# A change to a kernel

A Trainium2 kernel in raw Bass. Each change is traced through the code before it is run; then its result is given, and at the end why.

## The inputs

From the reference program:

~~~python
kernel_name = 'mk_conv_attn_hybrid_d2_conv_nhwc256_r4_748602'
~~~

The reference program's inputs, by name, type and shape:

~~~text
x: float32 [8, 16, 16, 64]
L0_conv_om_kernel: float32 [3, 3, 64, 27]
L0_conv_om_bias: float32 [27]
L0_conv_kernel: float32 [576, 64]
L0_conv_bias: float32 [1, 1, 1, 64]
L1_attn_ln_gamma: float32 [64]
L1_attn_ln_beta: float32 [64]
L1_attn_f_in_proj_w: float32 [256, 64]
L1_attn_f_conv_w: float32 [128, 1, 4]
L1_attn_f_conv_b: float32 [128]
L1_attn_f_x_proj_w: float32 [48, 128]
L1_attn_f_dt_proj_w: float32 [128, 16]
L1_attn_f_dt_proj_b: float32 [128]
L1_attn_f_A_log: float32 [128, 16]
L1_attn_f_D: float32 [128]
L1_attn_f_out_proj_w: float32 [64, 128]
L1_attn_b_in_proj_w: float32 [256, 64]
L1_attn_b_conv_w: float32 [128, 1, 4]
L1_attn_b_conv_b: float32 [128]
L1_attn_b_x_proj_w: float32 [48, 128]
L1_attn_b_dt_proj_w: float32 [128, 16]
L1_attn_b_dt_proj_b: float32 [128]
L1_attn_b_A_log: float32 [128, 16]
L1_attn_b_D: float32 [128]
L1_attn_b_out_proj_w: float32 [64, 128]
L1_ffn_W_gat: float32 [64, 16]
L1_ffn_att_src: float32 [4, 4]
L1_ffn_att_dst: float32 [4, 4]
L1_ffn_b_gat: float32 [16]
L1_ffn_ln_gamma: float32 [16]
L1_ffn_ln_beta: float32 [16]
L1_ffn_W1: float32 [4, 64, 128]
L1_ffn_b1: float32 [4, 128]
L1_ffn_W2: float32 [4, 128, 64]
L1_ffn_b2: float32 [4, 64]
L1_ffn_edge_index: int32 [2, 262144]
~~~

## The kernel

This version passes the check below. Parts that the changes do not touch are left out, as marked.

~~~python
from contextlib import ExitStack
import concourse.bass as bass
from concourse import mybir
P = 128
BATCH, HEIGHT, WIDTH, C = 8, 16, 16, 64
SEQ = HEIGHT * WIDTH
T = BATCH * SEQ
NT = T // P
K2 = 9
OM = 3 * K2
OMW = 32
DI, DS, DTR, TAPS = 128, 16, 16, 4
SEQP = SEQ + 2 * (TAPS - 1)
HALF = T // 2
# ... lines 15 to 17 left out
HI, LO = 32, 64
# ... lines 19 to 27 left out
NO_KEY = -float(1 << 26)
CAP = 56
W = 56
# ... lines 31 to 41 stand in the diff
HEADS, EXP = 4, 4
HE = HEADS * EXP
ROW = HE + HEADS
# ... lines 45 to 51 left out
GROUP = 4
SLOTS = GROUP + 1
# ... lines 54 to 60 left out
AX = mybir.AxisListType.X
class Link:
    def __init__(self, eng, sem):
        self.eng, self.sem, self.n = eng, sem, 0
    def __call__(self, ins):
        self.go(ins)
        self.wait()
    def go(self, ins):
        self.n += 1
        ins.then_inc(self.sem, 1)
    def wait(self):
        self.eng.wait_ge(self.sem, self.n)
def program(nc, a, out):
    with ExitStack() as ctx:
        def sb(name, shape, dt=F32):
            return ctx.enter_context(nc.sbuf_tensor(name, shape, dt))
# ... lines 77 to 81 left out
        class Arena:
            def __init__(self, name, words):
                self.mem, self.words, self.top = sb(name, [P, words]), words, 0
            def __call__(self, n, dt=F32, parts=P):
                lo, words = self.top, n if dt != BF16 else (n + 1) // 2
                self.top += words
                assert self.top <= self.words, self.top
# ... lines 89 to 95 stand in the diff
        pl = sb("pl", [P, 1])
        pf = sb("pf", [P, 1])
        iota_y = sb("iota_y", [P, 2, K2 * HEIGHT])
        iota_x = sb("iota_x", [P, K2, WIDTH])
# ... lines 100 to 103 left out
        iota_j = sb("iota_j", [P, NPO])
        tiebreak = sb("tiebreak", [P, EXP, EXP])
        w_om2 = sb("w_om2", [P, 3, OMW])
# ... lines 107 to 113 stand in the diff
        xp_w = [sb(f"xp_w{d}", [P, 96]) for d in range(2)]
        xd_w = [sb(f"xd_w{d}", [DTR, DI]) for d in range(2)]
        dt_w = [sb(f"dt_w{d}", [P, DI]) for d in range(2)]
# ... lines 117 to 128 left out
        x_tok = sb("x_tok", [P, NT, C])
        st6 = sb("st6", [P, BATCH, 6])
        mv = sb("mv", [P, BATCH, 2])
# ... lines 132 to 135 left out
        msk = sb("msk", [P, NT, K2])
        lns = sb("lns", [P, 6, NT])
# ... lines 138 to 147 left out
        slot = sb("slot", [P, CAP])
# ... lines 149 to 155 left out
        hist_s = sb("hist_s", [P, LO])
# ... lines 157 to 162 left out
        atmp = sb("atmp", [P, NPO, HE])
# ... lines 164 to 168 left out
        acc = sb("acc", [P, HEADS, EXP, NPO])
        g1 = sb("g1", [P, HEADS, NPO])
# ... lines 171 to 178 stand in the diff
        att_blk = hr_words[0:HE, 2 * FOLD + 2 * C:2 * FOLD + 2 * C + HEADS]
        o_wt = [g4[:].rearrange("p h x j -> p (h x j)")[0:C, DI * d:DI * d + DI] for d in range(2)]
        at_words = atmp[:].rearrange("p j n -> p (j n)")
# ... lines 182 to 191 left out
        one_hi = ar(HI * HCH, BF16).rearrange("p (v e) -> p v e", v=HI)
        one_lo = ar(LO * HCH, BF16).rearrange("p (v e) -> p v e", v=LO)
        s_buf = [ar(K2 * SEQ).rearrange("p (k y x) -> p k y x", k=K2, x=WIDTH)]
        s_t = [ar(2 * K2 * P).rearrange("p (n q) -> p n q", n=2 * K2) for _ in range(2)]
        xk = [ar(2 * K2 * C).rearrange("p (t n) -> p t n", t=2) for _ in range(2)]
        wy = ar(NT * K2 * HEIGHT).rearrange("p (t k y) -> p t k y", t=NT, k=K2)
# ... lines 198 to 205 left out
        assert ar.top <= (HI + LO) * HCH // 2
# ... lines 207 to 212 left out
        look = ar(CAP * P, BF16).rearrange("p (c q) -> p c q", c=CAP)
# ... lines 214 to 216 left out
        assert ar.top <= (HI + LO) * HCH // 2
        ar.top = wy_end
        cw_b = [ar(TAPS * DI).rearrange("p (k c) -> p k c", k=TAPS) for _ in range(2)]
        om_t = s_t[1].rearrange("p n q -> p (n q)")[:, 0:TPQ * P]
# ... lines 221 to 269 left out
        xpad = br(BATCH * (HEIGHT + 2) * (WIDTH + 2)).rearrange("p (b y x) -> p b y x", b=BATCH, x=WIDTH + 2)
        xc = br(T, parts=C).rearrange("p (b q) -> p b q", b=BATCH)
        wx = br(NT * K2 * WIDTH).rearrange("p (t k x) -> p t k x", t=NT, k=K2)
        xn2 = wx.rearrange("p t k x -> p (t k x)")[:, 0:NT * 2 * C].rearrange("p (t r c) -> p t r c", t=NT, r=2)
        s2_at = br.top
        s_buf.append(br(K2 * SEQ).rearrange("p (k y x) -> p k y x", k=K2, x=WIDTH))
        s_rows = [b.rearrange("p k y x -> p k (y x)") for b in s_buf]
# ... lines 277 to 294 left out
        nb_t = br(ROW * WC_MAX)
        res_d = nc.dram_tensor("res_scratch", [T, C], F32).ap()
# ... lines 297 to 303 stand in the diff
            onehot_ready onehot_used hist_ready hist_out hist_back
            ln_var ln_std res_ready res_out res_back xn_ready xn2_ready xnt_psum xnt_ready taps_ready
# ... lines 306 to 317 left out
        def _(sp):
            x_tiles = a["x"].rearrange("(t p) c -> p t c", p=P)
            for r in range(2):
                sp.dma_start(x_dup[:, :, r, :], x_tiles).then_inc(s["xdup_in"], 16)
            om_k = a["om_kernel"].rearrange("(y x) c n -> x c y n", x=3)
            for r in range(2):
                sp.dma_start(w_om2[C * r:C * r + C, :, 0:OM], om_k[r]).then_inc(s["wconv_in"], 16)
# ... lines 325 to 331 stand in the diff
            for d, pre in enumerate(PRE):
                sp.dma_start(cw_b[d], a[pre + "conv_w"].to_broadcast([P, TAPS * DI])
                             .rearrange("p (k c) -> p k c", k=TAPS)).then_inc(s["cw_in"], 16)
                for r in range(2):
                    sp.dma_start(in_w[d][C * r:C * r + C, :], a[pre + "in_w"]).then_inc(s["cw_in"], 16)
            for d, pre in enumerate(PRE):
                sp.dma_start(vec[d][:], a[pre + "vec"]).then_inc(s["wmamba_in"], 16)
                sp.dma_start(xd_w[d][:], a[pre + "xd_w"]).then_inc(s["wmamba_in"], 16)
                for r in range(3):
                    sp.dma_start(xp_w[d][:, 32 * r:32 * r + 32], a[pre + "xp_w"][:, DTR:DTR + 2 * DS]).then_inc(s["wmamba_in"], 16)
                sp.dma_start(dp_w[d][:], a[pre + "dp_w"]).then_inc(s["wmamba_in"], 16)
                sp.dma_start(neg_a[d][:], a[pre + "a_log"]).then_inc(s["wmamba_in"], 16)
                sp.dma_start(o_w[d][:, 0:C], a[pre + "o_w"]).then_inc(s["wmamba_in"], 16)
            for r in range(2):
                sp.dma_start(gb[C * r:C * r + C, :], a["ln_gb"]).then_inc(s["gb_in"], 16)
            sp.dma_start(w_gat[:], a["w_gat"]).then_inc(s["wffn_in"], 16)
            for r in range(2):
                sp.dma_start(w1[C * r:C * r + C], a["w1"].rearrange("e c n -> c e n")).then_inc(s["wffn_in"], 16)
            sp.dma_start(b1[:], a["b1"]).then_inc(s["wffn_in"], 16)
            sp.dma_start(w2[:], a["w2"].rearrange("e h n -> h e n")).then_inc(s["wffn_in"], 16)
            sp.dma_start(b2[:], a["b2"].to_broadcast([96, EXP * C])).then_inc(s["wffn_in"], 16)
            sp.dma_start(att[:].rearrange("p a n -> p (a n)"), a["att"].to_broadcast([P, 2 * HE])).then_inc(s["att_in"], 16)
            sp.dma_start(rows16[:].rearrange("p a n -> p (a n)"), a["rows16"].to_broadcast([P, 3 * HE])).then_inc(s["att_in"], 16)
# ... lines 355 to 357 left out
            for g in range(NT // TPQ):
                sp.wait_ge(s["res_ready"], g + 1)
                sp.dma_start(res_d.rearrange("(t p) c -> p t c", p=P)[:, TPQ * g:TPQ * g + TPQ], x_tok[:, TPQ * g:TPQ * g + TPQ]).then_inc(s["res_out"], 16)
            sp.wait_ge(s["res_out"], 16 * (NT // TPQ))
            sp.wait_ge(s["xn_ready"], NT // TPQ)
            sp.dma_start(resb, res_d.rearrange("(p j) c -> p j c", p=P)).then_inc(s["res_back"], 16)
            sp.wait_ge(s["hist_ready"], 1)
            sp.dma_start(cnt_d.rearrange("g (h l) -> (g h) l", l=LO), hist_s[:]).then_inc(s["hist_out"], 16)
# ... lines 366 to 370 left out
            sp.dma_start(last[:], tab_d[LAST:T, :].to_broadcast([P, ROW])).then_inc(s["last_in"], 16)
# ... lines 372 to 380 left out
        def _(g):
            k = Link(g, s["pool_step"])
            k(g.memset(ident[:], 0.0))
            k(g.affine_select(out=ident[:], in_=ident[:], compare_op=ALU.not_equal, fill=1.0, base=0,
                              pattern=[[-1, P]], channel_multiplier=1))
# ... lines 386 to 392 stand in the diff
                              pattern=[[-2, P // 2], [0, 2]], channel_multiplier=1))
            k(g.affine_select(out=pv, in_=pv, compare_op=ALU.is_ge, fill=0.0, base=1,
# ... lines 395 to 397 left out
            for i2 in range(2):
                k(g.iota(iota_y[:, i2, :], pattern=[[1, 3], [0, 3], [-1, HEIGHT]], base=8 * i2 - 1, channel_multiplier=0,
                         allow_small_or_imprecise_dtypes=True))
            k(g.iota(iota_x[:], pattern=[[0, 3], [1, 3], [-1, WIDTH]], base=-1, channel_multiplier=0,
# ... lines 402 to 408 left out
            for part in range(3):
                k(g.affine_select(out=sel[:], in_=sel[:], compare_op=ALU.not_equal, fill=1.0, base=-32 * part,
                                  pattern=[[-1, 32]], channel_multiplier=1))
            k(g.memset(tiebreak[:], 1.0))
            g.affine_select(out=tiebreak[:], in_=tiebreak[:], compare_op=ALU.is_gt, fill=0.0, base=0,
                            pattern=[[1, EXP], [-1, EXP]], channel_multiplier=0).then_inc(s["const_ready"], 1)
# ... lines 415 to 421 left out
            def tap_weights(d):
                for r in range(2):
                    rr, tap = slice(C * r, C * r + C), (r if d == 0 else 1 - r)
# ... lines 425 to 440 stand in the diff
                    tap_weights(0)
                elif i == 5:
                    tap_weights(1)
                elif i == 7:
                    g.wait_ge(s["wmamba_in"], WMAMBA)
                    for d in range(2):
                        g.tensor_tensor(diag_d[d][:], ident[:], vec[d][:, 2:3].to_broadcast([P, P]), ALU.mult).then_inc(s["diag_ready"], 1)
                        g.wait_ge(s["diag_ready"], d + 1)
            for d in range(2):
                g.wait_ge(s["mid_ready"], d + 1)
                g.tensor_tensor(bc3[d][0:32, :], r1[0:32, :], bc3[d][0:32, :], ALU.subtract).then_inc(s["bc_ready"], 1)
# ... lines 452 to 477 left out
            with g.If(rounds > 0):
                g.wait_ge(s["tab_out"], 16)
                with g.Fori(0, rounds) as r:
                    with g.Fori(0, 8) as c:
# ... lines 482 to 485 left out
                        g.indirect_dma_start(out=left_row[:, 0:ROW], out_offset=None, in_=tab_d,
                                             in_offset=bass.IndirectOffsetOnAxis(ap=left_idx[:, 0:1], axis=0)).then_inc(s["left_row_in"], 16)
# ... lines 488 to 494 left out
                        g.dma_start(left_all.rearrange("p e r -> p (e r)"), left_d.to_broadcast([P, P * (ROW + 1)])).then_inc(s["left_in"], 16)
# ... lines 496 to 498 left out
            for w in range(W):
                g.indirect_dma_start(out=nb[:, w, :], out_offset=None, in_=tab_d,
                                     in_offset=bass.IndirectOffsetOnAxis(ap=src_idx[:, w:w + 1], axis=0)).then_inc(s[f"nb_in{sum(w >= x for x in W_AT[1:])}"], 16)
# ... lines 502 to 505 left out
            k(g.tensor_tensor(ev, ev, gate[:, jj].rearrange("p j e -> p (j e)").unsqueeze(2).to_broadcast([P, POOL_NODES * EXP, C]), ALU.mult))
# ... lines 507 to 510 left out
        def _(pe):
            pe.wait_ge(s["ident_ready"], 1)
            pe.wait_ge(s["xdup_in"], 32)
# ... lines 514 to 517 left out
            pe.wait_ge(s["const_ready"], 1)
            pe.wait_ge(s["stats_ready"], 1)
            pe.matmul(ps[:, 4, 0:2 * BATCH], pairmat[:], ms[:].rearrange("p b s -> p (b s)"), start=True, stop=True).then_inc(s["pair_ready"], 1)
            pe.wait_ge(s["wconv_in"], 96)
            def om_all():
                pe.wait_ge(s["ompad_ready"], 2)
                for ky in range(3):
                    for q in range(OMQ):
# ... lines 526 to 528 left out
                        pe.matmul(ps[OMW * q:OMW * q + OMW, 4, :], w_om2[:, ky, :], xpad[:, 2 * q:2 * q + 2, ky:ky + HEIGHT, 0:WIDTH],
                                  start=(ky == 0), stop=False, tile_position=(0, OMW * q))
                for ky in range(3):
                    for q in range(OMQ):
                        m = pe.matmul(ps[OMW * q:OMW * q + OMW, 4, :], w_om1[:, ky, :], xpad[0:C, 2 * q:2 * q + 2, ky:ky + HEIGHT, 2:2 + WIDTH],
                                      start=False, stop=(ky == 2), tile_position=(0, OMW * q))
                m.then_inc(s["omt_psum"], 1)
            def om_turn():
                pe.wait_ge(s["omt_ready"], 1)
                for i in range(TPQ):
                    m = pe.transpose(ps[:, 5, P * i:P * i + P], om_t[:, P * i:P * i + P], ident[:])
                m.then_inc(s["om_ready"], 1)
            def xk_part(n):
                b, tau, hf = n // 4, (n // 2) % 2, n % 2
                if n >= 1:
                    pe.wait_ge(s["xk_ready"], n)
                pe.matmul(ps[:, 7, 0:288], xc[:, b, P * tau:P * tau + P],
                          w_cv[:].rearrange("p k n -> p (k n)")[:, 288 * hf:288 * hf + 288], start=True, stop=True).then_inc(s["xk_psum"], 1)
            def conv_tail(i):
                b = i // 2
                pe.wait_ge(s["st_ready"], 3 * i + 3)
                pe.wait_ge(s["xk_ready"], 4 * b + 4)
                if i >= 2:
                    pe.wait_ge(s["t1_ready"], i - 1)
# ... lines 553 to 563 stand in the diff
                pe.wait_ge(s["hist_ready"], 1)
                for c in range(CAP):
                    m = pe.matmul(ps[:, 4, P:2 * P], tri[:], own1[:, c, :], start=(c == 0), stop=(c == CAP - 1))
# ... lines 567 to 573 left out
            def hist_chunk(ch):
                pe.wait_ge(s["onehot_ready"], ch + 1)
                for e in range(0, CHUNKS[ch][1], 4):
                    for q in range(4):
                        m = pe.matmul(ps[32 * q:32 * q + 32, 4, 0:LO], one_hi[:, :, e + q], one_lo[:, :, e + q],
                                      start=(ch == 0 and e == 0), stop=(ch == len(CHUNKS) - 1 and e == CHUNKS[ch][1] - 4),
# ... lines 580 to 584 left out
            for n in range(4):
                xk_part(n)
            for i in range(NT):
                pe.wait_ge(s["s_ready"], i + 1)
                pe.wait_ge(s["s2_ready"], i + 1)
                for q in range(3):
                    n = 3 * i + q
                    if n >= 2:
                        pe.wait_ge(s["st_ready"], n - 1)
                    for v in range(6):
                        t = 6 * q + v
# ... lines 596 to 603 stand in the diff
                    pe.wait_ge(s["fold_const"], 1)
                    pe.wait_ge(s["xk_ready"], 2 * NT)
                    pe.matmul(ps[0:HE, 7, 0:2 * C], w_gat[:], cent, start=True, stop=True).then_inc(s["fold_psum"], 1)
                    pe.matmul(ps[:, 7, 192:192 + HE], cent, w_gat[:], start=True, stop=True).then_inc(s["fold_psum"], 1)
                elif i == NT - 1:
# ... lines 609 to 616 left out
                if i < NT - 2:
                    xk_part(5 + 2 * i)
                if i in COUNT_AT:
                    hist_chunk(COUNT_AT.index(i))
                elif i == BASE_AT:
                    owners_before()
                elif i == TABLE_AT:
# ... lines 624 to 628 left out
            for i in range(NT):
                if i in (0, NT - TPQ):
                    pe.wait_ge(s["xn2_ready"], 1 + (i > 0))
                m = pe.transpose(ps[:, i // 4, (i % 4) * P:(i % 4) * P + P], xn2[:, i].rearrange("p r c -> p (r c)"), ident[:])
                if i in (NT - TPQ - 1, NT - 1):
                    m.then_inc(s["xnt_psum"], 1)
            pe.wait_ge(s["fold_ready"], 7)
            pe.wait_ge(s["wmamba_in"], WMAMBA)
# ... lines 637 to 696 left out
            def rows_c(d, hf, i0, slot):
                pe.wait_ge(s["c_ready"], slot + 1)
# ... lines 699 to 718 left out
            for blk in range(4):
# ... lines 720 to 730 left out
                with pe.Fori(0, DS // GROUP - 1) as it:
                    n, slot = it * GROUP + 16 * blk, it * SLOTS + (4 * blk + 1) * SLOTS
# ... lines 733 to 792 left out
            for n in range(2 * EXP):
# ... lines 794 to 796 left out
                for r in range(2):
                    rr = slice(C * r, C * r + C)
# ... lines 799 to 804 left out
        def _(act):
            f = act.activation
            k = Link(act, s["act_step"])
            act.wait_ge(s["var_ready"], 1)
            f(gnv[:, 1, :], gnv[:, 0, :], ACT.Sqrt).then_inc(s["std_ready"], 1)
            act.wait_ge(s["const_ready"], 1)
            act.wait_ge(s["gn_ready"], 1)
            for b in range(BATCH):
                f(xpad[C:P, b, 1:1 + HEIGHT, 0:WIDTH], ps[C:P, b // 2, (b % 2) * SEQ:(b % 2) * SEQ + SEQ].rearrange("p (y x) -> p y x", x=WIDTH),
                  ACT.Identity, scale=gnv[C:P, 1, b:b + 1], bias=gnv[C:P, 2, b:b + 1]).then_inc(s["xhat2_ready"], 1)
            act.wait_ge(s["xhat_ready"], BATCH)
            f(xc.rearrange("p b (y x) -> p b y x", x=WIDTH), xpad[0:C, :, 1:1 + HEIGHT, 1:1 + WIDTH], ACT.Copy).then_inc(s["xc_ready"], 1)
# ... lines 817 to 819 left out
            def hats(q):
                ii = slice(TPQ * q, TPQ * q + TPQ)
                act.wait_ge(s["off_ready"], q + 1)
                f(wx[:, ii], wx[:, ii], ACT.Abs, bias=pl[:]).then_inc(s["abs_step"], 1)
                f(wy[:, ii], wy[:, ii], ACT.Abs, bias=ph[:]).then_inc(s["abs_step"], 1)
                act.wait_ge(s["abs_step"], 2 * q + 1)
                f(wx[:, ii], wx[:, ii], ACT.Relu, scale=-1.0, bias=1.0)
                act.wait_ge(s["abs_step"], 2 * q + 2)
                f(wy[:, ii], wy[:, ii], ACT.Relu, scale=-1.0, bias=1.0)
                f(msk[:, ii], om[:, ii, 2 * K2:OM], ACT.Sigmoid).then_inc(s["hat_ready"], 1)
            def xk_copy(n):
                b, tau, hf = n // 4, (n // 2) % 2, n % 2
                act.wait_ge(s["xk_psum"], n + 1)
                if b >= 2:
                    act.wait_ge(s["conv_out"], 2 * b - 2)
                f(xk[b % 2][:, tau, 288 * hf:288 * hf + 288], ps[:, 7, 0:288], ACT.Copy).then_inc(s["xk_ready"], 1)
            def ln_root(n):
                sl = slice(TPQ * (n // 2), TPQ * (n // 2) + TPQ)
                act.wait_ge(s["ln_var"], n + 1)
# ... lines 839 to 845 stand in the diff
                for q in range(3):
# ... lines 847 to 856 stand in the diff
                    for r in range(2):
                        rr, at = slice(C * r, C * r + C), FOLD * r + C
# ... lines 859 to 861 left out
                if i < NT - 2:
                    xk_copy(5 + 2 * i)
                if i == NT - 2:
                    act.wait_ge(s["fold_psum"], 3)
                    for r in range(2):
                        rr, at = slice(C * r, C * r + C), FOLD * r + C + HE
                        f(fold[rr, at:at + HEADS], ps[rr, 7, 192 + HE:192 + ROW], ACT.Copy).then_inc(s["fold_ready"], 1)
                elif i == NT - 1:
# ... lines 870 to 873 left out
            act.wait_ge(s["s_ready"], NT)
            act.wait_ge(s["s2_ready"], NT)
            for part in range(2):
                sl = slice(0, NT - TPQ) if part == 0 else slice(NT - TPQ, NT)
                act.wait_ge(s["xn_ready"], 3 + part)
                f(xn2[:, sl, 0, :], x_tok[:, sl], ACT.Copy)
                f(xn2[:, sl, 1, :], x_tok[:, sl], ACT.Copy).then_inc(s["xn2_ready"], 1)
                if part == 0:
                    ln_root(6)
                    ln_root(7)
            act.wait_ge(s["gb_in"], 32)
            act.wait_ge(s["da_zero"], 1)
            for part in range(2):
                act.wait_ge(s["xnt_psum"], part + 1)
                bb = slice(0, 6) if part == 0 else slice(6, 8)
                for r in range(2):
                    rr = slice(C * r, C * r + C)
                    f(xnt[rr, bb, TAPS - 1 - r:TAPS - 1 - r + SEQ], ps[rr, 3 * part:3 + part, :].rearrange("p b n -> p (b n)").rearrange("p (b s) -> p b s", s=SEQ),
                      ACT.Identity, scale=gb[rr, 0:1], bias=gb[rr, 1:2]).then_inc(s["xnt_ready"], 1)
            act.wait_ge(s["wmamba_in"], WMAMBA)
# ... lines 894 to 901 left out
            cols = [slice(HALF * hf, HALF * hf + HALF) for hf in range(2)]
# ... lines 903 to 906 left out
            for d in range(2):
                for hf in range(2):
                    act.wait_ge(s["xs_psum"], 2 * d + hf + 1)
                    f(xs[d][:, cols[hf]], banks(4 * d + 2 * hf, 2), ACT.Silu, bias=vec[d][:, 0:1]).then_inc(s["xs_ready"], 1)
# ... lines 911 to 917 left out
                for hf in range(2):
                    act.wait_ge(s["dt_psum"], 2 * d + hf + 1)
                    if d == 0:
                        f(dtv[d][:, cols[hf]], banks(2 * hf, 2), ACT.Relu, bias=vec[d][:, 1:2]).then_inc(s["sp_relu"], 1)
                    f(uu[d][:, cols[hf]], banks(4 * d + 2 * hf, 2), ACT.Abs, bias=vec[d][:, 1:2]).then_inc(s["sp_abs"], 1)
# ... lines 923 to 925 left out
                f(sp_ln[d], uu[d], ACT.Ln, bias=1.0).then_inc(s["sp_ln"], 1)
# ... lines 927 to 944 left out
            for d in range(2):
# ... lines 946 to 948 left out
                for hf in range(2):
                    blk, c0 = 2 * d + hf, hf * HALF
                    src = dtv[d][:, c0:c0 + HALF].rearrange("p (b s) -> p b s", s=SEQ)[:, :, lo:lo + SEQ - 1]
# ... lines 952 to 959 left out
            act.wait_ge(s["ln_var"], 9)
            f(lns[:, 4, :], lns[:, 3, :], ACT.Sqrt).then_inc(s["ln_std"], 1)
# ... lines 962 to 964 left out
            def hidden(n):
# ... lines 966 to 969 left out
                f(hid[n % 2], banks(6, 2), ACT.Gelu, bias=b1[:, e:e + 1]).then_inc(s["hid_ready"], 1)
# ... lines 971 to 999 left out
            act.wait_ge(s["ln_var"], 10)
            f(gs[:, 4, :], gs[:, 3, :], ACT.Sqrt).then_inc(s["ln_std"], 1)
            act.wait_ge(s["ln_var"], 11)
            f(gate[:], gate[:], ACT.Exp).then_inc(s["ln_std"], 1)
        @block.vector
        def _(v):
            k = Link(v, s["dve_step"])
            def bc(ap, axis, n):
                shape = list(ap.unsqueeze(axis).shape)
                shape[axis] = n
                return ap.unsqueeze(axis).to_broadcast(shape)
# ... lines 1011 to 1020 left out
            k.wait()
            for b in range(BATCH):
                k.go(v.bn_aggr(out=mv[:, b, :], in_=st6[:, b, :]))
            k.wait()
            k(v.tensor_copy(ms[:, :, 0], mv[:, :, 0]))
            k(tt(ms[:, :, 1], mv[:, :, 0], mv[:, :, 0], ALU.mult))
            tt(ms[:, :, 1], ms[:, :, 1], mv[:, :, 1], ALU.add).then_inc(s["stats_ready"], 1)
# ... lines 1028 to 1035 left out
            v.wait_ge(s["const_ready"], 1)
            for b in range(BATCH):
                ts(xpad[0:C, b, 1:1 + HEIGHT, 1:1 + WIDTH], ps[0:C, b // 2, (b % 2) * SEQ:(b % 2) * SEQ + SEQ].rearrange("p (y x) -> p y x", x=WIDTH),
                   gnm[0:C, b, 0:1], gnv[0:C, 1, b:b + 1], ALU.subtract, ALU.mult).then_inc(s["xhat_ready"], 1)
# ... lines 1040 to 1044 left out
            v.wait_ge(s["edge_in"], 32)
# ... lines 1046 to 1062 left out
            def read_om():
                v.wait_ge(s["om_ready"], 1)
                tt(om[:].rearrange("p (q i) n -> p i q n", q=OMQ), ps[:, 5, :].rearrange("p (i q n) -> p i q n", i=TPQ, q=OMQ)[:, :, :, 0:OM],
                   b_om[:].unsqueeze(1).unsqueeze(1).to_broadcast([P, TPQ, OMQ, OM]), ALU.add).then_inc(s["om_read"], 1)
            def offsets(q):
                ii = slice(TPQ * q, TPQ * q + TPQ)
                for i2 in range(2):
                    jj = slice(TPQ * q + i2, TPQ * q + TPQ, 2)
                    k.go(tt(wy[:, jj], bc(om[:, jj, 0:2 * K2:2], 3, HEIGHT),
                            bc(iota_y[:, i2, :].rearrange("p (k y) -> p k y", k=K2), 1, TPQ // 2), ALU.add))
                tt(wx[:, ii], bc(om[:, ii, 1:2 * K2:2], 3, WIDTH), bc(iota_x[:], 1, TPQ), ALU.add).then_inc(s["off_ready"], 1)
            def masks(q):
                ii = slice(TPQ * q, TPQ * q + TPQ)
                v.wait_ge(s["hat_ready"], q + 1)
                k(ts(msk[:, ii], msk[:, ii], 2.0, None, ALU.mult))
                tt(wx[:, ii], wx[:, ii], bc(msk[:, ii], 3, WIDTH), ALU.mult).then_inc(s["wx_ready"], 1)
            read_om()
            v.wait_ge(s["om_read"], 1)
            offsets(0)
# ... lines 1082 to 1089 left out
            def digits():
                k(ts(code, listed, -1.0, None, ALU.mult))
                k.go(ts(code_src, code, (1 << SRC_BITS) - 1, None, ALU.bitwise_and))
                k.go(ts(code_lo, code, SRC_BITS - 1, 2 * (LO - 1), ALU.arith_shift_right, ALU.bitwise_and))
                k(ts(code_hi, code, SRC_BITS + 6, None, ALU.arith_shift_right))
                k.go(stt(out=lo_b[:], in0=code_src, scalar=float(LAST), in1=code_lo, op0=ALU.is_lt, op1=ALU.add))
                k.go(v.tensor_copy(hi_b[:], code_hi))
                k(ts(counted, code_src, LAST - 0.5, NO_KEY, ALU.is_gt, ALU.mult))
                k(tt(listed, listed, counted, ALU.add))
            def conv_sum(i):
                v.wait_ge(s["conv_out"], i + 1)
                tt(x_tok[:, i, :], x_tok[:, i, :], ps[:, 5 + i % 2, 0:C], ALU.add).then_inc(s["t1_ready"], 1)
            def norm(dst, src, diff, sq, st, n, width, out_sem):
                k(v.tensor_reduce(out=st[:, 0, :], in_=src, axis=AX, op=ALU.add))
                k(ts(st[:, 1, :], st[:, 0, :], 1.0 / width, None, ALU.mult))
                k(tt(diff, src, bc(st[:, 1, :], 2, width), ALU.subtract))
                k(tt(sq, diff, diff, ALU.mult))
                k(v.tensor_reduce(out=st[:, 2, :], in_=sq, axis=AX, op=ALU.add))
                ts(st[:, 3, :], st[:, 2, :], 1.0 / width, 1e-5, ALU.mult, ALU.add).then_inc(s["ln_var"], 1)
                v.wait_ge(s["ln_std"], n)
                k(v.reciprocal(st[:, 5, :], st[:, 4, :]))
                m = tt(dst, diff, bc(st[:, 5, :], 2, width), ALU.mult)
                if out_sem is None:
# ... lines 1113 to 1146 stand in the diff
                        m = ts(one_lo[:, x - HI, 0:en], lo_b[:, e0:e0 + en], float(2 * (x - HI)), None, ALU.is_equal)
                    if x < HI + LO - 1:
                        k.go(m)
                    else:
                        m.then_inc(s["onehot_ready"], 1)
            def extract(r):
                k(v.max(out=comp[:, 8 * r:8 * r + 8], in_=listed))
                k(v.match_replace(out=listed, in_to_replace=comp[:, 8 * r:8 * r + 8], in_values=listed, imm_value=NO_KEY))
# ... lines 1155 to 1161 stand in the diff
                k(ts(int_a[:, 0, :], key_i[:], SRC_BITS + 4, None, ALU.arith_shift_right))
                k(ts(owner[:], int_a[:, 0, :], float(OWNER0), None, ALU.add))
                k(v.tensor_copy(owner_b[:], owner[:]))
                k(ts(int_a[:, 0, :], key_i[:], 4, 127, ALU.arith_shift_right, ALU.bitwise_and))
                k(ts(dig[:, 0, :], int_a[:, 0, :], 1.0, None, ALU.add))
                k(ts(int_a[:, 1, :], key_i[:], SRC_BITS, 15, ALU.arith_shift_right, ALU.bitwise_and))
                k(ts(int_a[:, 2, :], key_i[:], 15, None, ALU.bitwise_and))
                k(stt(out=dig[:, 1, :], in0=int_a[:, 2, :], scalar=16.0, in1=int_a[:, 1, :], op0=ALU.mult, op1=ALU.add))
                k(v.memset(same[:, 0:1], 0.0))
                k(tt(same[:, 1:CAP], owner[:, 1:CAP], owner[:, 0:CAP - 1], ALU.is_equal))
                k(v.tensor_tensor_scan(run[:], same[:], same[:], 0.0, ALU.mult, ALU.add))
            def owner_rows():
                v.wait_ge(s["onehot_used"], len(CHUNKS))
                v.tensor_copy(hist_s[:], ps[:, 4, 0:LO]).then_inc(s["hist_ready"], 1)
                tt(own1, bc(iota_n[:], 1, CAP), bc(owner_b[:], 2, P), ALU.is_equal).then_inc(s["own_ready"], 1)
            def ranks():
                v.wait_ge(s["own_ready"], 1)
                v.wait_ge(s["base_psum"], 1)
# ... lines 1180 to 1186 stand in the diff
                k(tt(slot1, bc(iota_n[:, 0:W], 1, CAP), bc(slot[:], 2, W), ALU.is_equal))
                k.go(tt(pay[:, :, 0, :], slot1, bc(dig[:, 0, :], 2, W), ALU.mult))
                tt(pay[:, :, 1, :], slot1, bc(dig[:, 1, :], 2, W), ALU.mult).then_inc(s["pay_ready"], 1)
            def left_over():
                k(ts(same[:], slot[:], W - 0.5, -2.0 * NO_KEY, ALU.subtract, ALU.mult))
                k(tt(comp, same[:], comp, ALU.min))
                ts(key_tmp, keys[:], 0.5 - KEY0, 0.0, ALU.is_gt, ALU.add, accum_out=nleft[:, 0:1]).then_inc(s["left_count"], 1)
            def slot_list():
# ... lines 1195 to 1200 left out
                k(ts(jslot[:, 1, :], ell[:, 0, :], 1.0, 0.0, ALU.subtract, ALU.max))
# ... lines 1202 to 1205 left out
                k(ts(pen[:], pen[:], 1.0, BIG, ALU.subtract, ALU.mult))
            def left_rounds():
                v.wait_ge(s["left_psum"], 1)
# ... lines 1209 to 1273 stand in the diff
                k(v.memset(xnt[rr, :, 0:TAPS - 1 - r], 0.0))
                m = v.memset(xnt[rr, :, TAPS - 1 - r + SEQ:SEQP], 0.0)
                if r:
                    m.then_inc(s["da_zero"], 1)
                else:
                    k(m)
            conv_sum(NT - 2)
            ln_end(2)
            conv_sum(NT - 1)
            v.wait_ge(s["t1_ready"], NT)
            ln_first(3)
            ln_second(3)
            ln_end(3)
            left_rounds()
            def rests(d):
                for hf in range(2):
                    cols = slice(HALF * hf, HALF * hf + HALF)
                    v.wait_ge(s["hi_ready"], 2 * d + hf + 1)
                    tt(r1[:, cols], banks(4 - 4 * d + 2 * hf, 2, 64), bc3[d][0:64, cols], ALU.subtract).then_inc(s["rest_ready"], 1)
                v.wait_ge(s["rest_ready"], 2 * d + 2)
                v.tensor_copy(bc3[d][0:64, :], r1).then_inc(s["mid_ready"], 1)
            def softplus_low(d):
                v.wait_ge(s["sp_exp"], d + 1)
                k(ts(sp_c[d], uu[d], 1.0, 1.0, ALU.add, ALU.subtract))
                k(tt(sp_c[d], uu[d], sp_c[d], ALU.subtract))
# ... lines 1299 to 1308 left out
            for hf in range(2):
                cols = slice(HALF * hf, HALF * hf + HALF)
# ... lines 1311 to 1357 left out
            v.wait_ge(s["wffn_in"], 96)
# ... lines 1359 to 1361 left out
            tt(b2_part[0:32, :], b2_rest[0:32, :], b2_part[0:32, :], ALU.subtract).then_inc(s["b2_ready"], 1)
# ... lines 1363 to 1365 left out
            for grp, (j0, j1, bank) in enumerate(J_BANK):
                v.wait_ge(s["t2_psum"], grp + 1)
                for j in range(j0, j1):
                    v.bn_stats(out=st16[:, j, :], in_=tokens(grp)[:, j - j0, 0:C]).then_inc(s["stats2"], 1)
# ... lines 1370 to 1372 left out
            k.wait()
            ts(lns[:, 3, :], mv16[:, :, 1], 1e-5, None, ALU.add).then_inc(s["ln_var"], 1)
            v.wait_ge(s["ln_std"], 9)
            k(v.reciprocal(lns[:, 5, :], lns[:, 4, :]))
            for grp, (j0, j1, bank) in enumerate(J_BANK):
                tt(hrow[:, j0:j1, :], tokens(grp)[:, :, C:FOLD], bc(lns[:, 5, j0:j1], 2, ROW), ALU.mult).then_inc(s["h_ready"], 1)
            for grp, (j0, j1, bank) in enumerate(J_BANK):
                for j in range(j0, j1):
                    ts(v_tok[:, j, :], tokens(grp)[:, j - j0, 0:C], mv16[:, j, 0:1], lns[:, 5, j:j + 1], ALU.subtract, ALU.mult).then_inc(s["v_ready"], 1)
            for grp, (j0, j1, bank) in enumerate(J_BANK):
                v.tensor_copy(t2[:, j0:j1, :], tokens(grp)[:, :, 0:C]).then_inc(s["t2_ready"], 1)
            v.wait_ge(s["att_in"], 32)
# ... lines 1385 to 1421 left out
            def left_edges(n, c, at):
                done = [0]
                def step(ins):
                    done[0] += 1
                    ins.then_inc(s["left_step"], 1)
                    v.wait_ge(s["left_step"], at + done[0])
# ... lines 1428 to 1438 left out
                for q in range(P // LW):
# ... lines 1440 to 1452 left out
                    tt(flat(left_w), flat(left_w), bc(mc2, 2, LW), ALU.subtract).then_inc(s["left_e"], 1)
# ... lines 1454 to 1477 left out
            for c in range(WCH):
# ... lines 1479 to 1489 left out
                tt(flat(e_w), flat(e_w), bc(mc2, 2, wc), ALU.subtract).then_inc(s["e_in"], 1)
# ... lines 1491 to 1498 left out
                k.wait()
# ... lines 1500 to 1518 left out
            tt(gate[:], sc[:], bc(gs[:, 0, :], 2, EXP), ALU.subtract).then_inc(s["ln_var"], 1)
            v.wait_ge(s["ln_std"], 11)
# ... lines 1521 to 1534 left out
            k.wait()
# ... lines 1536 to 1589 left out
~~~

## The check

Each version is built for the chip and then run in the instruction-level simulator with its race detector on. The run must end, and the outputs must be finite and agree with the reference within bounds. A version can fail by a data race, a semaphore race, a deadlock, NaN or inf, wrong values, a read of memory that it has not written, or a refusal by the build. The simulator fills memory that was never written with NaN and refuses most reads of bytes that still belong to an earlier tile. The race detector takes semaphore waits and drains, with what follows from them, as order. Queue order serves between TensorE's matmuls and transposes, except in the row-tile case below; on another engine it does not order a compute instruction's write after an earlier compute instruction's read, whatever the distance. It also counts as data races, when nothing orders them, two engines on one PSUM bank and 32-partition quadrant, reads included; two matmuls from different row tiles of one tiling mode into one bank and quadrant; and two Pool instructions in which different Q7 cores both read or both write the same 16 partitions, the cores being counted from each operand's start partition. A wait on an engine's compute instruction covers its earlier compute instructions. Most reads of SBUF or PSUM bytes last written under another tensor's name are refused, padding included.

## Change 1, to the kernel above

~~~diff
--- before.py
+++ after.py
@@ -31,11 +31,12 @@
 ROUNDS = CAP // 8
 OMQ = 4
 TPQ = NT // OMQ
-POOL_TAPS = 5
+DVE_TAPS = [5, 4] + [3] * (NT - 2)
 NPO = T // P
 W_AT = (0, 14, 28, 42, W)
 WCH = len(W_AT) - 1
 COUNT_AT, BASE_AT, TABLE_AT = (4, 7), 9, 13
+HATS_AT = (2, 5, 8)
 WC_MAX = max(b - a for a, b in zip(W_AT, W_AT[1:]))
 POOL_NODES = 5
 EARLY, MIDDLE = 2, 5
@@ -89,7 +90,6 @@
                 v = self.mem[0:parts, lo:lo + words]
                 return v if dt == F32 else v.bitcast(dt)
         ident = sb("ident", [P, P])
-        ones_f = sb("ones_f", [1, P])
         iota_pi = sb("iota_pi", [P, 1], I32)
         pi_tmp = sb("pi_tmp", [P, 2], I32)
         ph = sb("ph", [P, 1])
@@ -107,7 +107,7 @@
         w_om1 = sb("w_om1", [C, 3, OMW])
         b_om = sb("b_om", [P, OM])
         w_cv = sb("w_cv", [C, K2, C])
-        b_cv = sb("b_cv", [1, C])
+        b_cv = sb("b_cv", [P, C])
         in_w = [sb(f"in_w{d}", [P, 2 * DI]) for d in range(2)]
         w_tap = [sb(f"w_tap{d}", [P, TAPS // 2, DI]) for d in range(2)]
         vec = [sb(f"vec{d}", [P, 3]) for d in range(2)]
@@ -171,8 +171,7 @@
         g2 = sb("g2", [P, HEADS, NPO])
         g4 = sb("g4", [P, HEADS, EXP, NPO])
         agg = sb("agg", [P, NPO, HE])
-        lnd, lsq, un = (x.rearrange("p (t c) -> p t c", t=TPQ) for x in (
-            agg[:].rearrange("p j n -> p (j n)"), atmp[:].rearrange("p j n -> p (j n)"), acc[:].rearrange("p h x j -> p (h x j)")))
+        un = acc[:].rearrange("p h x j -> p (h x j)").rearrange("p (t c) -> p t c", t=TPQ)
         hr_words = hrow[:].rearrange("p j r -> p (j r)")
         fold = hr_words[:, 0:2 * FOLD]
         cent = hr_words[0:C, 2 * FOLD:2 * FOLD + 2 * C]
@@ -297,7 +296,7 @@
         tab_d = nc.dram_tensor("node_rows", [T, ROW], F32).ap()
         cnt_d = nc.dram_tensor("hist_scratch", [4, T], F32).ap()
         left_d = nc.dram_tensor("left_scratch", [1, P * (ROW + 1)], F32).ap()
-        names = """x_in edge_in wconv_in gb_in wmamba_in cw_in wffn_in att_in pool_step xdup_in ident_ready const_ready dve_step act_step
+        names = """x_in xb_ready edge_in wconv_in gb_in wmamba_in cw_in wffn_in att_in pool_step xdup_in ident_ready const_ready dve_step act_step
             xt_ready stats_ready pair_ready var_ready std_ready gn_ready xhat_ready xhat2_ready xc_ready
             ompad_ready omt_psum omt_ready om_ready om_read off_ready abs_step wx_ready
             hat_ready s_ready s2_ready st_psum st_ready xk_psum xk_ready conv_out t1_ready
@@ -325,7 +324,7 @@
             sp.dma_start(w_om1[:, :, 0:OM], om_k[2]).then_inc(s["wconv_in"], 16)
             sp.dma_start(b_om[:], a["om_bias"].to_broadcast([P, OM])).then_inc(s["wconv_in"], 16)
             sp.dma_start(w_cv[:], a["kernel"].rearrange("(k c) n -> c k n", c=C)).then_inc(s["wconv_in"], 16)
-            sp.dma_start(b_cv[:], a["bias"]).then_inc(s["wconv_in"], 16)
+            sp.dma_start(b_cv[:], a["bias"].to_broadcast([P, C])).then_inc(s["wconv_in"], 16)
             sp.dma_start(src_i, edge_v[0]).then_inc(s["edge_in"], 16)
             sp.dma_start(dst_i, edge_v[1]).then_inc(s["edge_in"], 16)
             sp.dma_start(x_tok[:], x_tiles).then_inc(s["x_in"], 16)
@@ -386,7 +385,6 @@
             g.sem_inc(s["ident_ready"], 1)
             g.memset(w_om2[:, :, OM:OMW], 0.0).then_inc(s["ompad_ready"], 1)
             g.memset(w_om1[:, :, OM:OMW], 0.0).then_inc(s["ompad_ready"], 1)
-            k(g.memset(ones_f[:], 1.0))
             k(g.memset(pairmat[:], 0.5))
             pv = pairmat[:].rearrange("p (g two) -> p g two", two=2)
             k(g.affine_select(out=pv, in_=pv, compare_op=ALU.is_ge, fill=0.0, base=0,
@@ -425,16 +423,17 @@
                     g.tensor_tensor(w_tap[d][rr], in_w[d][rr, 0:DI].unsqueeze(1).to_broadcast([C, TAPS // 2, DI]), cw_b[d][rr, tap:TAPS:2, :],
                                     ALU.mult).then_inc(s["taps_ready"], 1)
                     g.wait_ge(s["taps_ready"], 2 * d + r + 1)
+            g.wait_ge(s["x_in"], 16)
+            g.wait_ge(s["wconv_in"], 96)
+            g.tensor_tensor(x_tok[:], x_tok[:], b_cv[:].unsqueeze(1).to_broadcast([P, NT, C]), ALU.add).then_inc(s["xb_ready"], 1)
             for i in range(NT):
                 if i % TPQ == 0:
                     g.wait_ge(s["wx_ready"], i // TPQ + 1)
                 if i >= 2:
                     g.wait_ge(s["st_psum"], 3 * i - 3)
-                    if i % 2 == 0:
-                        g.wait_ge(s["s_ready"], i + 1)
-                kk = slice(K2 - POOL_TAPS, K2)
-                g.tensor_tensor(s_buf[i % 2][:, kk], wy[:, i, kk].unsqueeze(3).to_broadcast([P, POOL_TAPS, HEIGHT, WIDTH]),
-                                wx[:, i, kk].unsqueeze(2).to_broadcast([P, POOL_TAPS, HEIGHT, WIDTH]), ALU.mult).then_inc(s["s2_ready"], 1)
+                kk, nk = slice(DVE_TAPS[i], K2), K2 - DVE_TAPS[i]
+                g.tensor_tensor(s_buf[i % 2][:, kk], wy[:, i, kk].unsqueeze(3).to_broadcast([P, nk, HEIGHT, WIDTH]),
+                                wx[:, i, kk].unsqueeze(2).to_broadcast([P, nk, HEIGHT, WIDTH]), ALU.mult).then_inc(s["s2_ready"], 1)
                 if i == 3:
                     g.wait_ge(s["const_ready"], 1)
                     g.wait_ge(s["cw_in"], 96)
@@ -553,11 +552,10 @@
                 else:
                     pe.wait_ge(s["om_read"], 1)
                 o = ps[:, 5 + i % 2, 0:C]
-                pe.matmul(o, ones_f[:], b_cv[:], start=True, stop=False)
                 for t in range(K2):
                     for tau in range(2):
                         m = pe.matmul(o, s_t[i % 2][:, 2 * t + tau, :], xk[b % 2][:, tau, C * t:C * t + C],
-                                      start=False, stop=(t == K2 - 1 and tau == 1))
+                                      start=(t == 0 and tau == 0), stop=(t == K2 - 1 and tau == 1))
                 m.then_inc(s["conv_out"], 1)
             def owners_before():
                 pe.wait_ge(s["own_ready"], 1)
@@ -596,8 +594,8 @@
                         m = pe.transpose(ps[:, 2 * (n % 2) + v // 4, (v % 4) * P:(v % 4) * P + P],
                                          s_rows[i % 2][:, t // 2, (t % 2) * P:(t % 2) * P + P], ident[:])
                     m.then_inc(s["st_psum"], 1)
-                if i < NT - 2:
-                    xk_part(4 + 2 * i)
+                    if q == 1 and i < NT - 2:
+                        xk_part(4 + 2 * i)
                 if i == NT - 2:
                     pe.wait_ge(s["wffn_in"], 96)
                     pe.wait_ge(s["fold_in"], 48)
@@ -839,7 +837,8 @@
                 f(lns[:, 4, sl], lns[:, 3, sl], ACT.Sqrt).then_inc(s["ln_std"], 1)
             for n in range(4):
                 xk_copy(n)
-            hats(0)
+                if n == 1:
+                    hats(0)
             for i in range(NT):
                 if i >= 2:
                     act.wait_ge(s["conv_out"], i - 1)
@@ -847,10 +846,10 @@
                     n = 3 * i + q
                     act.wait_ge(s["st_psum"], n + 1)
                     f(s_t[i % 2][:, 6 * q:6 * q + 6, :].rearrange("p n q -> p (n q)"), banks(2 * (n % 2), 2)[:, 0:6 * P], ACT.Copy).then_inc(s["st_ready"], 1)
-                if i < NT - 2:
-                    xk_copy(4 + 2 * i)
-                if i in (3, 5, 7):
-                    hats(i // 2)
+                    if q == 1 and i < NT - 2:
+                        xk_copy(4 + 2 * i)
+                if i in HATS_AT:
+                    hats(HATS_AT.index(i) + 1)
                 if i == NT - 2:
                     act.wait_ge(s["fold_psum"], 2)
                     f(wg_t, ps[0:HE, 7, 0:2 * C], ACT.Copy).then_inc(s["fold_ready"], 1)
@@ -1113,34 +1112,42 @@
                     k(m)
                 else:
                     m.then_inc(out_sem, 1)
-            def center(sl, src):
-                k(v.tensor_reduce(out=lns[:, 0, sl], in_=src, axis=AX, op=ALU.add))
-                k(ts(lns[:, 1, sl], lns[:, 0, sl], 1.0 / C, None, ALU.mult))
-                k(tt(lnd, src, bc(lns[:, 1, sl], 2, C), ALU.subtract))
-                k(tt(lsq, lnd, lnd, ALU.mult))
-                k(v.tensor_reduce(out=lns[:, 2, sl], in_=lsq, axis=AX, op=ALU.add))
-                ts(lns[:, 3, sl], lns[:, 2, sl], 1.0 / C, 1e-5, ALU.mult, ALU.add).then_inc(s["ln_var"], 1)
+            def spread(g, src):
+                half = slice(TPQ * (g % 2), TPQ * (g % 2) + TPQ)
+                for j in range(TPQ):
+                    k.go(v.bn_stats(out=st6[:, half, :][:, j, :], in_=src[:, j, :]))
+                k.wait()
+                for j in range(TPQ):
+                    k.go(v.bn_aggr(out=mv[:, half, :][:, j, :], in_=st6[:, half, :][:, j, :]))
+                k.wait()
+                sl = slice(TPQ * g, TPQ * g + TPQ)
+                ts(lns[:, 3, sl], mv[:, half, 1], 1e-5, None, ALU.add).then_inc(s["ln_var"], 1)
+            def scaled(g, n, dst, src, done):
+                sl = slice(TPQ * g, TPQ * g + TPQ)
+                v.wait_ge(s["ln_std"], n)
+                k(v.reciprocal(lns[:, 5, sl], lns[:, 4, sl]))
+                for j in range(TPQ):
+                    m = ts(dst[:, j, :], src[:, j, :], mv[:, TPQ * (g % 2) + j, 0:1], lns[:, 5, TPQ * g + j:TPQ * g + j + 1], ALU.subtract, ALU.mult)
+                    if done is not None and j == TPQ - 1:
+                        m.then_inc(done, 1)
+                    else:
+                        k.go(m)
+                k.wait()
             def ln_first(g):
-                sl = slice(TPQ * g, TPQ * g + TPQ)
-                center(sl, x_tok[:, sl])
+                spread(g, x_tok[:, TPQ * g:TPQ * g + TPQ])
             def ln_second(g):
                 sl = slice(TPQ * g, TPQ * g + TPQ)
-                v.wait_ge(s["ln_std"], 2 * g + 1)
-                k(v.reciprocal(lns[:, 5, sl], lns[:, 4, sl]))
-                k(tt(un, lnd, bc(lns[:, 5, sl], 2, C), ALU.mult))
+                scaled(g, 2 * g + 1, un, x_tok[:, sl], None)
                 tt(x_tok[:, sl], x_tok[:, sl], un, ALU.add).then_inc(s["res_ready"], 1)
-                center(sl, un)
+                spread(g, un)
             def ln_end(g):
-                sl = slice(TPQ * g, TPQ * g + TPQ)
-                v.wait_ge(s["ln_std"], 2 * g + 2)
-                k(v.reciprocal(lns[:, 5, sl], lns[:, 4, sl]))
                 v.wait_ge(s["res_out"], 16 * g + 16)
-                tt(x_tok[:, sl], lnd, bc(lns[:, 5, sl], 2, C), ALU.mult).then_inc(s["xn_ready"], 1)
+                scaled(g, 2 * g + 2, x_tok[:, TPQ * g:TPQ * g + TPQ], un, s["xn_ready"])
             def onehots(ch, part):
                 e0, en = CHUNKS[ch]
                 if part == 0 and ch:
                     v.wait_ge(s["onehot_used"], ch)
-                for x in range(part * (HI + LO) // 2, (part + 1) * (HI + LO) // 2):
+                for x in range(part * (HI + LO) // 4, (part + 1) * (HI + LO) // 4):
                     if x < HI:
                         m = ts(one_hi[:, x, 0:en], hi_b[:, e0:e0 + en], float(x - HI // 2), None, ALU.is_equal)
                     else:
@@ -1155,7 +1162,7 @@
             def taps(i):
                 if i >= 2:
                     v.wait_ge(s["st_psum"], 3 * i - 3)
-                kk = slice(0, K2 - POOL_TAPS)
+                kk = slice(0, DVE_TAPS[i])
                 tt(s_buf[i % 2][:, kk], bc(wy[:, i, kk], 3, WIDTH), bc(wx[:, i, kk], 2, HEIGHT), ALU.mult).then_inc(s["s_ready"], 1)
             def edge_digits():
                 k(ts(key_i[:], comp, -1.0, None, ALU.mult))
@@ -1180,7 +1187,9 @@
                 k(ts(base_b[:], ps[:, 4, P:2 * P], float(P), None, ALU.min))
                 k(tt(look, own1, bc(base_b[:], 1, CAP), ALU.mult))
             def slots():
-                k(v.tensor_reduce(out=slot[:], in_=look, axis=AX, op=ALU.add))
+                for half in (P // 2, P // 4, P // 8):
+                    k(tt(look[:, :, 0:half], look[:, :, 0:half], look[:, :, half:2 * half], ALU.add))
+                k(v.tensor_reduce(out=slot[:], in_=look[:, :, 0:P // 8], axis=AX, op=ALU.add))
                 v.sem_inc(s["look_read"], 1)
                 k(tt(slot[:], slot[:], run[:], ALU.add))
             def payload():
@@ -1209,65 +1218,71 @@
                 k(v.reduce_max(nleft[0:1, 1:2], ps[0:1, 4, 3 * P:4 * P], AX))
                 k(ts(nleft_i[0:1, 1:2], nleft[0:1, 1:2], 7.0, None, ALU.add))
                 ts(nleft_i[0:1, 0:1], nleft_i[0:1, 1:2], 3, None, ALU.arith_shift_right).then_inc(s["left_known"], 1)
-            def edge_work(ch, part):
-                if ch == 0:
-                    if part:
-                        onehots(0, 0)
-                elif ch == 1:
-                    if part == 0:
-                        onehots(0, 1)
-                    else:
-                        for r in range(3):
-                            extract(r)
-                elif ch == 2:
-                    onehots(1, part)
-                elif ch == 3:
-                    if part == 0:
-                        for r in range(3, ROUNDS):
-                            extract(r)
-                    else:
-                        edge_digits()
-                elif ch == 4:
-                    if part:
-                        owner_rows()
-                elif ch == 5:
-                    if part:
-                        ranks()
-                elif part == 0:
+            def ahead(i):
+                if i == 7:
+                    edge_digits()
+                elif i == 10:
+                    owner_rows()
+                elif i == 12:
+                    ranks()
+                if i % TPQ == 0:
+                    masks(i // TPQ)
+                    v.wait_ge(s["wx_ready"], i // TPQ + 1)
+            def behind(i):
+                if i == 2:
+                    digits()
+                    onehots(0, 0)
+                elif i == 3:
+                    offsets(1)
+                    onehots(0, 1)
+                    onehots(0, 2)
+                elif i == 4:
+                    onehots(0, 3)
+                elif i == 5:
+                    for r in range(4):
+                        extract(r)
+                elif i == 6:
+                    for r in range(4, ROUNDS):
+                        extract(r)
+                    offsets(2)
+                elif i == 7:
+                    ln_first(0)
+                    onehots(1, 0)
+                elif i == 8:
+                    for part in range(1, 4):
+                        onehots(1, part)
+                elif i == 9:
+                    ln_second(0)
+                    offsets(3)
+                elif i == 10:
+                    ln_end(0)
+                elif i == 11:
+                    ln_first(1)
+                elif i == 12:
                     slots()
-                else:
+                elif i == 13:
+                    ln_second(1)
                     payload()
+                elif i == 14:
+                    left_over()
+                elif i == 15:
+                    ln_end(1)
+                    ln_first(2)
             masks(0)
             v.wait_ge(s["wx_ready"], 1)
             taps(0)
             taps(1)
             second_fold()
-            digits()
-            v.wait_ge(s["x_in"], 16)
-            for ch in range(NT // 2 - 1):
-                edge_work(ch, 0)
-                if ch % 2:
-                    masks((ch + 1) // 2)
-                    v.wait_ge(s["wx_ready"], (ch + 1) // 2 + 1)
-                taps(2 * ch + 2)
-                if ch + 1 < OMQ:
-                    offsets(ch + 1)
-                edge_work(ch, 1)
-                taps(2 * ch + 3)
-                if ch:
-                    conv_sum(2 * ch - 1)
-                conv_sum(2 * ch)
-                if ch >= 2 and ch % 2 == 0:
-                    if ch >= 4:
-                        ln_end(ch // 2 - 2)
-                    v.wait_ge(s["t1_ready"], 2 * ch)
-                    ln_first(ch // 2 - 1)
-                elif ch >= 3:
-                    ln_second(ch // 2 - 1)
-            k.wait()
-            left_over()
+            v.wait_ge(s["xb_ready"], 1)
+            for i in range(2, NT):
+                ahead(i)
+                taps(i)
+                if i >= 4:
+                    conv_sum(i - 4)
+                behind(i)
+            conv_sum(NT - 4)
+            ln_second(2)
             conv_sum(NT - 3)
-            ln_second(2)
             slot_list()
             for r in range(2):
                 rr = slice(C * r, C * r + C)
~~~

### Trace

1. Hunks in order.
- Constants: `DVE_TAPS` replaces `POOL_TAPS`; `HATS_AT = (2, 5, 8)`.
- `ones_f` goes; `b_cv` becomes [P, C], loaded by broadcast.
- `lnd`/`lsq` go; `un` stays over `acc`.
- New semaphore `xb_ready`.
- Pool adds the bias into `x_tok`, drops a wait on `s_ready`, and takes 4, 5 or 6 taps.
- PE drops the bias matmul; `start` moves to (t, tau) = (0, 0); `xk_part(4+2i)` moves after q == 1. ACT mirrors this and moves `hats`.
- DVE: layer norm by `bn_stats`/`bn_aggr` in `st6`, `mv`; one-hots in four parts; `look` folded before its reduce; a new schedule `ahead`/`behind`.

2. Bias. `wconv_in` receives 2+1+1+1+1 = 6 DMAs, 96, and Pool waits 96 and `x_in` 16. The operands are fp32 in SBUF, all from partition 0. DVE waits `xb_ready` 1 before its first `conv_sum`. In `conv_tail` the first of 18 matmuls has `start=True` and covers all 64 columns, the others accumulate. The bias now enters exactly once, through `x_tok`.

3. Tap split. At i=0 DVE writes taps 0..4 and Pool 5..8; at i=1, 0..3 and 4..8; from i=2, 0..2 and 3..8. Does Pool at i=2 write taps 3 and 4, which DVE wrote at i=0, unordered once the `s_ready` wait is gone? Pool waits `st_psum` 3, and PE reached that only after `s_ready` 1, `s2_ready` 1 and all transposes of tile 0. The chain orders both the write and the reads. At i=15 the wait is `st_psum` 42, tile 13 done: the same buffer.

4. `xk` move. ACT at tile i, q=1 may wait `conv_out` 2b-2; at i=4, b=3, that is 4. PE's call of `conv_tail` is in left-out lines. If it follows the q loop as tail i-1, then q=2 at i=4 needs `st_ready` 13, already given, and `xk_part(12)` needs `xk_ready` 12, given. `conv_tail(3)` needs `t1_ready` 2, that is `conv_sum(1)`, at DVE step 5, whose taps need `st_psum` 12. No cycle appears.

5. Offsets and hats. `hats(1)` at the end of ACT tile 2 needs `offsets(1)` in `behind(3)`; `taps(3)` needs only `st_psum` 6. `hats(2)` at tile 5 needs `behind(6)`: `taps(6)` needs 15 and `conv_sum(2)` needs `conv_out` 3, both reachable. `hats(3)` at tile 8 needs `behind(9)`, where `ln_second(0)` comes first and waits `ln_std` 1. That requires `ln_root(0)` on ACT by tile 7. Its call is left out. The old `ln_var` 1 came after `taps(7)`, and new increments come at DVE steps 7, 9, 11, 13, 15, the odd steps after which the old ones came too. Roots at odd tiles from 7 would fit; nothing printed establishes a deadlock.

6. One-hots. 96/4 = 24 rows per part; part 3 ends at x=95 and increments `onehot_ready`. PE at tile 4 needs `behind(4)`, reached after `taps(4)` and `conv_sum(0)`. PE at tile 7 needs `behind(8)`, whose `taps(8)` needs `st_psum` 21, tile 6. `owner_rows` in `ahead(10)` precedes what PE needs at `BASE_AT` 9, and `ranks` at step 12 follows it. `payload` at step 13 serves `TABLE_AT`.

7. `look`: folds of 64, 32, 16 leave columns 0:16. Each row of `own1` holds at most one 1 and `base_b` is at most 128, so bf16 sums are exact; `k` waits after each.

8. Layer norm storage. Group g uses half g%2 of `st6` and `mv`. The order is first, second, end per group, so `un` is rewritten only after `ln_end`. Hidden lines of `slot_list` run while `un` of group 2 lives; whether they touch `acc` cannot be seen. `ln_end` waits `res_out` 16g+16 before writing `x_tok`; the next result DMA is issued only after the next `ln_second`. In `scaled` all reads of `mv` are waited before `spread` rewrites it in `ln_second`.

9. Removed waits. The old loop had `v.wait_ge(s["t1_ready"], 2 * ch)` before `ln_first`: at ch=2, value 4, covering `conv_sum(3)`. In the new loop at i=7 the DVE runs `taps(7)`, then `conv_sum(3)`: a wait on `conv_out` 4, then `tt(x_tok[:, 3, :], ...).then_inc(s["t1_ready"], 1)`. Next is `behind(7)`, whose first call is `ln_first(0)`, so `spread` issues `k.go(v.bn_stats(...))` for j=0..3 over `x_tok[:, 0:4]`.
Does anything between wait for `conv_sum(3)`? `k.go` only increments `dve_step`, and `k.wait()` comes after j=3 has been issued. `conv_out` is a wait on PE before the write. Tiles 0..2 are covered: `conv_sum(2)` at step 6 is followed by `extract`, whose `k` waits. Tile 3 is not.

10. Do three intervening `bn_stats` close it? The Trainium skill's vector-engine page says the DRAIN does not make a same-engine read after a write safe, and reports that one intervening op removed the stale read in a measurement. That measurement is not a semaphore or a drain instruction, which are what the race detector takes as order. The kernel keeps `v.wait_ge(s["t1_ready"], NT)` before `ln_first(3)`, with the same distance of three. The suspicion stands.

11. The same happens at i=11: `conv_sum(7)` then `ln_first(1)`, reading `x_tok[:, 7]`. At i=15 `ln_end(1)` lies between `conv_sum(11)` and `ln_first(2)`, and its `k(v.reciprocal(...))` waits, which covers the write.

12. Weighing. The fault met first is the unordered write and read of `x_tok[:, 3, :]` on the vector engine at step 7, present on every schedule. The left-out `ln_root` placement and `slot_list` are lesser risks. The forecast is a data race report, with some doubt whether queue distance is accepted for a read after a write.

Verdict before the run: it fails with a data race (chance of passing: 35 in 100).

### Result

The version failed with a data race.

~~~text
RaceCondition: Single-core race (core 0)
READ(x_tok) without proper synchronization with prior op WRITE(x_tok) which is DVE instruction #217, but this READ is only synchronized with DVE instructions through #215.
Prior Instruction I-4250 : DVE TensorTensor wait:S[conv_out]>=4 out=[dt.float32@x_tok_set+192:[[1024, 128], [1, 64]]] in=[dt.float32@x_tok_set+192:[[1024, 128], [1, 64]], dt.float32@ps_set+3072:[[4096, 128], [1, 64]]] op=AluOpType.add  update:S[t1_ready]++1
Current Instruction I-4254 : DVE BNStats out=[dt.float32@st6_set+18:[[48, 128], [1, 6]]] in=[dt.float32@x_tok_set+192:[[1024, 128], [1, 64]]]  update:S[dve_step]++1
~~~

## Trying a fix

Step 9 found it: #217 (I-4250) is `conv_sum(3)` raising `t1_ready` to 4, and I-4254 is the `bn_stats` with j=3, ordered only through #215. A `t1_ready` wait for `TPQ * g + TPQ` inside `ln_first` also mends step 11's `x_tok[:, 7]`.

~~~diff
--- before.py
+++ after.py
@@ -1135,4 +1135,5 @@
                 k.wait()
             def ln_first(g):
+                v.wait_ge(s["t1_ready"], TPQ * g + TPQ)
                 spread(g, x_tok[:, TPQ * g:TPQ * g + TPQ])
             def ln_second(g):
~~~

The counts 4, 8, 12 and 16 equal the `conv_sum` calls already issued before `ln_first(0)` to `ln_first(3)`, so each wait ends and covers the read tiles without a new cycle. Later faults may have been hidden: `un` must now survive `slot_list` in `acc`, `edge_digits` runs before `onehots(1, 0)`, and the `ln_root` calls are left out. The old order makes these likely sound, so a pass is favoured. Chance of passing: 73 in 100.

The patched version passed the check.

The run confirms the cure: the pair at step 7 is ordered, and no later fault was hidden. Chip behaviour stays open, as the patched version was not run on one. The wait also holds back three `bn_stats` that do not read the last tile. It adds nothing at g = 2 (step 11) or beside the kept `NT` wait. "The old order makes these likely sound" is false: `onehots(1, part)` preceded `edge_digits`, and `lnd` was what `ln_end` read.

## Why change 1 failed

The deciding rule is the check's: waits and drains order instructions, and queue distance on DVE does not. Before the change, `v.wait_ge(s["t1_ready"], 2 * ch)` ahead of `ln_first` protected these reads.

The vector-engine page of the Trainium skill says DRAIN does not make such a read safe, but in its measurements one intervening op removed the stale read. Three `bn_stats` intervene here, and no run on a chip is shown, so harm on a chip is unclear.

The trace in hindsight. The forecast was right. Step 9 decided it, finding the dropped wait and tile 3 as the one uncovered tile of group 0. Step 10 rightly refused to count three intervening `bn_stats` as order, and the message settles that doubt.

Step 11's second race, `conv_sum(7)` with `ln_first(1)`, was not reached by the failing run. The patched version closes it with the wait for 8. Steps 4 and 5 rested on left-out lines (the `conv_tail` and `ln_root` calls), as did step 8 on `slot_list`. The patched version keeps that code and passes, so the check finds no fault there.

To carry over. When a loop is rescheduled or a reduction is rewritten from waited calls to `k.go` calls, list each removed same-engine wait and check that a wait or drain, or what follows from one, still orders the last producer, here `conv_sum`, before each read of its bytes. Intervening instructions on DVE do not count as order for the race detector.
